# A change to a kernel

A Trainium2 kernel in raw Bass. Each change is traced through the code before it is run; then its result is given, and at the end why.

## The inputs

From the reference program:

~~~python
kernel_name = 'mk_conv_seq_d1_conv_nhwc128_r4_9134ee'
~~~

The reference program's inputs, by name, type and shape:

~~~text
x: float32 [8, 16, 128, 32]
L0_conv_g1: float32 [32]
L0_conv_b1: float32 [32]
L0_conv_qkv_w: float32 [32, 96]
L0_conv_qkv_b: float32 [96]
L0_conv_rpb: float32 [441, 4]
L0_conv_proj_w: float32 [32, 32]
L0_conv_proj_b: float32 [32]
L0_conv_g2: float32 [32]
L0_conv_b2: float32 [32]
L0_conv_fc1_w: float32 [32, 128]
L0_conv_fc1_b: float32 [128]
L0_conv_fc2_w: float32 [128, 32]
L0_conv_fc2_b: float32 [32]
~~~

## The kernel

This version passes the check below. Parts that the changes do not touch are left out, as marked.

~~~python
from contextlib import ExitStack
import concourse.bass as bass
from concourse import mybir
B, H, W, C = 8, 16, 128, 32
HEADS, HD = 4, 8
WH, WW, SHIFT = 4, 32, 2
TOK = WH * WW
GW = W // WW
NG = H // WH
WPI = GW * NG
F = 4 * C
IMG = WPI * C
SCALE = HD ** -0.5
EPS = 1e-5
SLOT_PARTS = ((0, 0, 0, 1, 2, 1), (2, 1, 0, 0, 0, 1))
HIGH, MID, LOW = 0, 1, 2
AUX = 6
NBUF = 3
ROW = GW * 2 * NG * TOK
PAIRS = B * WPI // 2
PPI = WPI // 2
GROUPS = PAIRS // 2
OCTETS = PAIRS // 4
LEAD = 4
AV_LAG = 2
NPROB = 4
_WIDTHS = dict(g1=1, b1=1, qkb=2, qks=1, colscale=128, wqk=256, ident=128,
# ... lines 28 to 32 left out
NPCOL = _at
PSPLIT = PCOL["g2"][0]
def swin_kernel(nc, x, params, rel_i_in, rel_j_in, aux_in, scratch, out):
    fp32, bf16 = mybir.dt.float32, mybir.dt.bfloat16
    ALU, ACT, AX = mybir.AluOpType, mybir.ActivationFunctionType, mybir.AxisListType
    with ExitStack() as ctx:
        def sb(name, shape, dt=fp32):
            return ctx.enter_context(nc.sbuf_tensor(name, shape, dt))
        def sem(name):
            return ctx.enter_context(nc.semaphore(name))
        def two(name):
            return [sem(name + "0"), sem(name + "1")]
        X = sb("X", [128, B * IMG])
        par = sb("par", [128, NPCOL])
        def P(name):
            lo, hi = PCOL[name]
            return par[:, lo:hi]
# ... lines 50 to 72 left out
        xc = sb("xc", [128, 2, IMG])
        sq = sb("sq", [128, 2, IMG])
        yn = sb("yn", [128, 2, IMG])
        yT = sb("yT", [128, 2, 512])
        yT2 = sb("yT2", [128, B, 512])
# ... lines 78 to 83 left out
        rec = sb("rec", [128, 32])
        onorm = sb("onorm", [128, 256])
        onT = sb("onT", [128, 256])
        mT2 = sb("mT2", [128, 512])
        res = sb("res", [128, 2, IMG])
        hT = [t[:, 2, :].bitcast(fp32) for t in (q_rows, k_rows)]
        def psum(name, cols):
            return ctx.enter_context(nc.psum_tensor(name, [128, cols], fp32))
        ps1, ps2, pq = psum("ps1", 1024), psum("ps2", 1024), psum("pq", 1024)
        pav, pch = psum("pav", 512), psum("pch", 512)
        Q0, Q1 = pq[:, 0:512], pq[:, 512:1024]
        FC1 = (ps1, pq, ps2)
        d_x = [sem(f"d_x{b}") for b in range(B)]
        d_par, d_reli, d_relj = two("d_par"), sem("d_reli"), sem("d_relj")
        d_aux = [sem(f"d_aux{i}") for i in range(NBUF)]
        d_scr = [sem("d_scr_hi"), sem("d_scr_mid"), sem("d_scr_lo")]
        d_first = two("d_first")
        d_qk = [sem(f"d_qk{i}") for i in range(NBUF)]
        d_m = two("d_m")
        d_out = two("d_out")
        zero_q, zero_k, va_ready, half_ready = sem("zero_q"), sem("zero_k"), sem("va_ready"), sem("half_ready")
        w_ready, b_ps, b_ready, pb_ps, pb_ready = (sem("w_ready"), sem("b_ps"), sem("b_ready"), sem("pb_ps"),
                                                   sem("pb_ready"))
        ident_ready, reli_ready = sem("ident_ready"), sem("reli_ready")
        relj_hi, relj_rest, relj_mid, relj_ready = sem("relj_hi"), sem("relj_rest"), sem("relj_mid"), sem("relj_ready")
        sum_done, mean_done, xc_done, sq_done = two("sum_done"), two("mean_done"), two("xc_done"), two("sq_done")
        vsum_done, var_done, rstd_done, yn_done = two("vsum_done"), two("var_done"), two("rstd_done"), two("yn_done")
        yTp_done = two("yTp_done")
        yT_done, yT2_done, xpb_done = sem("yT_done"), sem("yT2_done"), sem("xpb_done")
# ... lines 113 to 116 left out
        s2_done, exp_done, av_done = sem("s2_done"), sem("exp_done"), sem("av_done")
# ... lines 118 to 120 left out
        fc1_done, gelu_done, fc2_done = sem("fc1_done"), sem("gelu_done"), sem("fc2_done")
        mT2_done, mlp_done, res_done = sem("mT2_done"), sem("mlp_done"), sem("res_done")
        block = ctx.enter_context(nc.Block())
        def after(eng, s, count):
            if count > 0:
                eng.wait_ge(s, count)
        def first_norm(n):
            return (1, 0) if n == 1 else (0, max(n - 1, 0))
        def second_norm(m):
            return 1, m + 1
        def img(b):
            return X[:, b * IMG:(b + 1) * IMG]
        def per_window(t):
            return t.rearrange("p (n c) -> p n c", c=C)
        def gather_first(eng, part, qk, half):
            eng.wait_ge(d_scr[part], 16)
            eng.wait_ge((zero_q, zero_k)[qk], 1)
            for s in range(6):
                if SLOT_PARTS[qk][s] == part:
                    dst = (q_rows, k_rows)[qk][s:128:8, 0, :].rearrange("p (a n) -> p a n", a=GW)
                    src = scratch[0, part, qk].rearrange("a e n -> e a n")
                    eng.dma_start(dst[:, 2 * half:2 * half + 2], src[:, 2 * half:2 * half + 2]) \
                        .then_inc(d_first[half], 16)
        def window_rows(P_, hh, wi):
            at = ((P_ % PPI // 2 * 2 + hh) * NG + 2 * (P_ % 2) + wi) * TOK
            return slice(at, at + TOK)
        def gathered(n):
            return 16 * (13 * (n // NBUF) + (12 if n % NBUF else 0))
        FIRST = -LEAD
        @block.sync
        def _(sp):
# ... lines 152 to 155 left out
            def aux_rows(i):
                sp.wait_ge(zero_q, i + 1)
                sp.dma_start(q_rows[AUX:128:8, i, :].bitcast(fp32), aux_in[0]).then_inc(d_aux[i], 16)
                sp.wait_ge(zero_k, i + 1)
                sp.dma_start(k_rows[AUX:128:8, i, :].bitcast(fp32), aux_in[1]).then_inc(d_aux[i], 16)
# ... lines 161 to 166 left out
            def scatter(n, part):
                if n > 2:
                    sp.wait_ge(d_qk[(n - 2) % NBUF], gathered(n - 2))
                if n == 2:
                    for half in range(2):
                        sp.wait_ge(d_first[half], 192)
                sp.wait_ge((hi_done, mid_done, lo_done)[part], 2 * n + 2)
                sp.dma_start(scratch[n % 2, part].rearrange("a b e n -> (a b e) n"),
                             parts[:, n % 2, part, :, :].rearrange("p a n -> p (a n)")).then_inc(d_scr[part], 16)
            def gather(n, part, qk):
                sp.wait_ge(d_scr[part], 16 * (n + 1))
                if n >= NBUF:
                    sp.wait_ge(s2_done, PPI * (n - NBUF + 1))
                else:
                    sp.wait_ge((zero_q, zero_k)[qk], n + 1)
                for s in range(6):
                    if SLOT_PARTS[qk][s] == part:
                        dst = (q_rows, k_rows)[qk][s:128:8, n % NBUF, :].rearrange("p (a n) -> p a n", a=GW)
                        src = scratch[n % 2, part, qk].rearrange("a e n -> e a n")
                        sp.dma_start(dst, src).then_inc(d_qk[n % NBUF], 16)
            def clear_max(n):
                sp.wait_ge(s2_done, PPI * (n - NBUF + 1))
                dst = q_rows[AUX:128:32, n % NBUF, :].bitcast(fp32)
                sp.dma_start(dst, aux_in[0, 0:1, :].to_broadcast([4, ROW // 2])).then_inc(d_qk[n % NBUF], 16)
            def send_max(k):
                b, wx = k // GW, k % GW
                for at, t, done in ((AUX, m_hi, mhi_done), (AUX + 32, m_mid, mmid_done)):
                    sp.wait_ge(done, k + 1)
                    sp.dma_start(q_rows[at:128:64, b % NBUF, wx * 1024:(wx + 1) * 1024],
                                 t[:, k % 2, :]).then_inc(d_m[k % 2], 16)
# ... lines 197 to 203 left out
            for p in range(FIRST, PAIRS):
# ... lines 205 to 213 left out
                if s == 1 and b + 4 < B:
                    sp.dma_start(img(b + 4), x[:, (b + 4) * IMG:(b + 5) * IMG]).then_inc(d_x[b + 4], 16)
                if n < B:
                    if s == 3 and n >= NBUF:
                        clear_max(n)
                    if s == 4:
                        scatter(n, HIGH)
                    if s == 5:
                        scatter(n, MID)
                        gather(n, HIGH, 0)
                    if s == 6:
                        scatter(n, LOW)
                        gather(n, HIGH, 1)
                    if s == 7:
                        gather(n, MID, 0)
                        gather(n, MID, 1)
            for m in range(B):
                sp.wait_ge(res_done, m + 1)
                sp.dma_start(out[:, m * IMG:(m + 1) * IMG], res[:, m % 2, :]).then_inc(d_out[m % 2], 16)
            for i in range(2):
                sp.wait_ge(d_out[i], 16 * (B // 2))
        @block.gpsimd
        def _(pool):
            pool.memset(q_rows[:, 0, :].bitcast(fp32), 0.0).then_inc(zero_q, 1)
            pool.memset(neghalf[:], -0.5).then_inc(half_ready, 1)
            pool.memset(va[:], 0.0).then_inc(va_ready, 1)
            pool.wait_ge(va_ready, 1)
            pool.memset(va[:, :, 16:].rearrange("p a (n c) -> p a n c", c=32)[:, :, :, HD:HD + 1],
                        1.0).then_inc(va_ready, 1)
            pool.wait_ge(half_ready, 1)
            def center(t, n):
                i, seq = t
                pool.wait_ge(mean_done[i], seq + 1)
                after(pool, yn_done[i], seq)
                pool.tensor_tensor(per_window(xc[:, i, :]), per_window(img(n)),
                                   mean[:, i, :].unsqueeze(2).to_broadcast([128, WPI, C]),
                                   ALU.subtract).then_inc(xc_done[i], 1)
            def power(t):
                i, seq = t
                pool.wait_ge(var_done[i], seq + 1)
                after(pool, yn_done[i], seq)
                pool.tensor_tensor(rstd[:, i, :], var[:, i, :], neghalf[:], ALU.pow).then_inc(rstd_done[i], 1)
            def scale(t):
                i, seq = t
                pool.wait_ge(rstd_done[i], seq + 1)
                pool.wait_ge(xc_done[i], seq + 1)
                after(pool, yTp_done[i], seq)
                pool.tensor_tensor(per_window(yn[:, i, :]), per_window(xc[:, i, :]),
                                   rstd[:, i, :].unsqueeze(2).to_broadcast([128, WPI, C]),
                                   ALU.mult).then_inc(yn_done[i], 1)
            def low_part(n, hh):
                pool.wait_ge(mid_done, 2 * n + hh + 1)
                after(pool, d_scr[LOW], 16 * (n - 1))
                pool.tensor_tensor(parts[:, n % 2, LOW, hh, :], rest[:, hh, :], parts[:, n % 2, MID, hh, :],
                                   ALU.subtract).then_inc(lo_done, 1)
            def add_proj_bias(b):
                pool.wait_ge(pb_ready, 1)
                pool.wait_ge(xc_done[first_norm(b)[0]], first_norm(b)[1] + 1)
                pool.tensor_tensor(per_window(img(b)), per_window(img(b)),
                                   pb[:].unsqueeze(1).to_broadcast([128, WPI, C]), ALU.add).then_inc(xpb_done, 1)
            power(first_norm(0))
            power(first_norm(1))
            for n in range(2):
                for hh in range(2):
                    low_part(n, hh)
            pool.memset(q_rows[:, 1, :].bitcast(fp32), 0.0).then_inc(zero_q, 1)
            center(first_norm(2), 2)
            power(first_norm(2))
            scale(first_norm(2))
            pool.memset(q_rows[:, 2, :].bitcast(fp32), 0.0).then_inc(zero_q, 1)
            for p in range(0, PAIRS + 1):
                b, s = p // PPI, p % PPI
                n = b + 2
                if s == 0 and 0 <= b - 2 < B:
                    scale(second_norm(b - 2))
                if s == 2 and b < B:
                    add_proj_bias(b)
                if s == 2 and b + 3 < B:
                    center(first_norm(b + 3), b + 3)
                if s == 2 and n < B:
                    low_part(n, 0)
                if s == 4 and b + 3 < B:
                    power(first_norm(b + 3))
                if s == 5 and n < B:
                    low_part(n, 1)
                if s == 5 and 0 <= b - 1 < B:
                    center(second_norm(b - 1), b - 1)
                if s == 6 and b + 3 < B:
                    scale(first_norm(b + 3))
                if s == 7 and 0 <= b - 1 < B:
                    power(second_norm(b - 1))
            i, seq = second_norm(B - 1)
            pool.wait_ge(xc_done[i], seq + 1)
            pool.wait_ge(vsum_done[i], seq)
            pool.tensor_tensor(sq[:, i, :], xc[:, i, :], xc[:, i, :], ALU.mult).then_inc(sq_done[i], 1)
            power(second_norm(B - 1))
            scale(second_norm(B - 1))
        @block.vector
        def _(dve):
            dve.memset(k_rows[:, 0, :].bitcast(fp32), 0.0).then_inc(zero_k, 1)
            def means(t, n):
                i, seq = t
                after(dve, xc_done[i], seq)
                dve.tensor_reduce(ssum[:, i, :], per_window(img(n)), AX.X, ALU.add).then_inc(sum_done[i], 1)
                dve.wait_ge(sum_done[i], seq + 1)
                dve.tensor_scalar(mean[:, i, :], ssum[:, i, :], 1.0 / C, None, ALU.mult).then_inc(mean_done[i], 1)
            def variances(t):
                i, seq = t
                dve.wait_ge(sq_done[i], seq + 1)
                after(dve, rstd_done[i], seq)
                dve.tensor_reduce(vsum[:, i, :], per_window(sq[:, i, :]), AX.X, ALU.add).then_inc(vsum_done[i], 1)
                dve.wait_ge(vsum_done[i], seq + 1)
                dve.tensor_scalar(var[:, i, :], vsum[:, i, :], 1.0 / C, EPS, ALU.mult, ALU.add).then_inc(var_done[i], 1)
            def center(t, n):
                i, seq = t
                dve.wait_ge(mean_done[i], seq + 1)
                after(dve, yn_done[i], seq)
                dve.tensor_tensor(per_window(xc[:, i, :]), per_window(img(n)),
                                  mean[:, i, :].unsqueeze(2).to_broadcast([128, WPI, C]),
                                  ALU.subtract).then_inc(xc_done[i], 1)
            def scale(t):
                i, seq = t
                dve.wait_ge(rstd_done[i], seq + 1)
                dve.tensor_tensor(per_window(yn[:, i, :]), per_window(xc[:, i, :]),
                                  rstd[:, i, :].unsqueeze(2).to_broadcast([128, WPI, C]),
                                  ALU.mult).then_inc(yn_done[i], 1)
            def remainder(n, hh, src):
                after(dve, lo_done, 2 * (n - 1) + hh + 1)
                dve.wait_ge(hi_done, 2 * n + hh + 1)
                dve.scalar_tensor_tensor(rest[:, hh, :], src, qk_bias[:, hh:hh + 1], parts[:, n % 2, HIGH, hh, :],
                                         ALU.add, ALU.subtract).then_inc(rest_done, 1)
            def row_max(j):
                k = j // 2
                if j % 2 == 0:
                    after(dve, mT_done, k - 1)
                dve.wait_ge(s1_done, j + 1)
                dst = negm[:, k % 2].rearrange("p (a g) -> p a g", g=NG)[:, :, 2 * (j % 2):2 * (j % 2) + 2]
                dve.tensor_reduce(dst, ps1[:].rearrange("p (a u n) -> p a u n", u=2, n=TOK), AX.X, ALU.max,
                                  negate=True).then_inc(max_done, 1)
            def middle_max(k):
                dve.wait_ge(mhi_done, k + 1)
                after(dve, d_m[k % 2], 32 * (k // 2))
                dve.tensor_tensor(m_mid[:, k % 2, :], Q1[0:16, 0:TOK], m_hi[:, k % 2, :],
                                  ALU.subtract).then_inc(mmid_done, 1)
            def normalize(q):
                dve.wait_ge(otok_done, q + 1)
                o = pch[:].rearrange("p (n c) -> p n c", c=16)
                after(dve, on_done, q)
                dve.reciprocal(rec[:].unsqueeze(2), o[:, :, HD:HD + 1]).then_inc(rec_done, 1)
                dve.wait_ge(rec_done, q + 1)
                dve.tensor_tensor(onorm[:].rearrange("p (n d) -> p n d", d=HD), o[:, :, 0:HD],
                                  rec[:].unsqueeze(2).to_broadcast([128, 32, HD]), ALU.mult).then_inc(on_done, 1)
            def add_attention(q):
                dve.wait_ge(proj_done, q + 1)
                dve.wait_ge(xpb_done, q // 2 + 1)
                xs = img(q // 2).rearrange("p (g t c) -> p t g c", g=NG, t=GW)[:, 2 * (q % 2):2 * (q % 2) + 2]
                dve.tensor_tensor(xs, xs, pch[:, 0:256].rearrange("p (t g c) -> p t g c", t=2, g=NG),
                                  ALU.add).then_inc(x2_done, 1)
            def mlp_out(m):
                dve.wait_ge(fc2_done, m + 1)
                after(dve, mlp_done, m)
                dve.tensor_scalar(mT2[:], pav[:], P("fc2b"), None, ALU.add).then_inc(mT2_done, 1)
            def add_residual(m):
                dve.wait_ge(mlp_done, m + 1)
                after(dve, d_out[m % 2], 16 * (m // 2))
                dve.tensor_tensor(res[:, m % 2, :], pch[:], img(m), ALU.add).then_inc(res_done, 1)
            dve.wait_ge(d_x[0], 16)
            means(first_norm(0), 0)
            center(first_norm(0), 0)
            dve.wait_ge(d_par[0], 16)
            dve.tensor_tensor(wqk_c[:].rearrange("p (a n) -> p a n", a=2), P("wqk").rearrange("p (a n) -> p a n", a=2),
                              P("colscale").unsqueeze(1).to_broadcast([128, 2, 128]), ALU.mult).then_inc(w_ready, 1)
            dve.wait_ge(w_ready, 1)
            dve.tensor_scalar(wqk[:], wqk_c[:], P("g1"), None, ALU.mult).then_inc(w_ready, 1)
            variances(first_norm(0))
            dve.wait_ge(d_x[1], 16)
            means(first_norm(1), 1)
            center(first_norm(1), 1)
            dve.wait_ge(b_ps, 1)
            dve.scalar_tensor_tensor(qk_bias[:], P("qkb"), P("qks"), ps1[:, 0:2], ALU.mult,
                                     ALU.add).then_inc(b_ready, 1)
            dve.wait_ge(b_ready, 1)
            scale(first_norm(0))
            variances(first_norm(1))
            dve.wait_ge(d_par[1], 16)
            dve.tensor_copy(b1wide[:], P("b1").to_broadcast([128, 128])).then_inc(w_ready, 1)
            dve.tensor_scalar(wv[:], P("wv"), P("g1"), None, ALU.mult).then_inc(w_ready, 1)
            remainder(0, 0, pch[:])
            remainder(0, 1, pav[:])
            scale(first_norm(1))
            dve.tensor_scalar(w1[:], P("w1"), P("g2"), None, ALU.mult).then_inc(w_ready, 1)
            dve.memset(k_rows[:, 1, :].bitcast(fp32), 0.0).then_inc(zero_k, 1)
            dve.wait_ge(b_ps, 2)
            dve.tensor_scalar(v_bias[:], ps1[:, 128:256], P("vb"), None, ALU.add).then_inc(b_ready, 1)
            dve.tensor_tensor(f_bias[:], ps1[:, 256:257], P("fc1b"), ALU.add).then_inc(b_ready, 1)
            for hh in range(2):
                remainder(1, hh, ps2[:, 512 * hh:512 * (hh + 1)])
            dve.wait_ge(pb_ps, 1)
            dve.tensor_tensor(pb[:], ps1[:, 512:512 + C], P("pb"), ALU.add).then_inc(pb_ready, 1)
            def relj_remainder(a):
                dve.wait_ge(relj_hi, a + 1)
                dve.scalar_tensor_tensor(relj32[:, 1024 * a:1024 * (a + 1)], relj_b[:, 1024 * a:1024 * (a + 1)],
                                         P("rsel")[0:96, 0:1], relj32[:, 1024 * a:1024 * (a + 1)], ALU.mult,
                                         ALU.add).then_inc(relj_rest, 1)
            def relj_low(a):
                dve.wait_ge(relj_mid, a + 1)
                dve.scalar_tensor_tensor(relj_b[:, 1024 * a:1024 * (a + 1)], relj_b[:, 1024 * a:1024 * (a + 1)],
                                         P("rsel")[0:96, 1:2], relj32[:, 1024 * a:1024 * (a + 1)], ALU.mult,
                                         ALU.add).then_inc(relj_ready, 1)
            relj32 = prob[0:96, 2:4, :].rearrange("p a n -> p (a n)")
            relj_b = rel_j[0:96].rearrange("p c e h n -> p (c e h n)")
# ... lines 425 to 431 left out
            def copy_oT(q):
                dve.wait_ge(av_done, 4 * q + 4)
                dve.wait_ge(otok_done, q)
                dve.tensor_copy(oT[:], pav[:]).then_inc(oT_done, 1)
            def copy_onT(q):
                dve.wait_ge(onTp_done, q + 1)
                dve.wait_ge(proj_done, q)
                dve.tensor_copy(onT[:], pch[:, 0:256]).then_inc(onT_done, 1)
            for p in range(FIRST, PAIRS):
                b, s = p // PPI, p % PPI
                n = b + 2
                if p % 4 == 0 and 0 <= (p - 8) // 4 < OCTETS:
                    add_attention((p - 8) // 4)
                if s == 1 and 3 <= b + 3 < B:
                    dve.wait_ge(d_x[b + 3], 16)
                    means(first_norm(b + 3), b + 3)
                if p % 4 == 2 and 0 <= (p - 6) // 4 < OCTETS:
                    normalize((p - 6) // 4)
                if p >= 0 and n < B and s in (2, 4):
                    remainder(n, s // 2 - 1, Q0)
                if s == 4 and 0 <= b - 1 < B:
                    dve.wait_ge(x2_done, 2 * b)
                    means(second_norm(b - 1), b - 1)
                if s == 5 and 3 <= b + 3 < B:
                    variances(first_norm(b + 3))
                if s == 7 and 0 <= b - 1 < B:
                    variances(second_norm(b - 1))
                if p % 2 == 0 and 0 <= (p + 2) // 2 < GROUPS:
                    middle_max((p + 2) // 2)
                if 0 <= p + LEAD < PAIRS:
                    row_max(p + LEAD)
                if p == 1:
                    dve.memset(k_rows[:, 2, :].bitcast(fp32), 0.0).then_inc(zero_k, 1)
            add_attention(OCTETS - 2)
            copy_oT(OCTETS - 1)
            normalize(OCTETS - 1)
            copy_onT(OCTETS - 1)
            mlp_out(0)
            add_attention(OCTETS - 1)
            dve.wait_ge(x2_done, OCTETS)
            means(second_norm(B - 1), B - 1)
            center(second_norm(B - 1), B - 1)
            add_residual(0)
            mlp_out(1)
            variances(second_norm(B - 1))
            add_residual(1)
            for m in range(2, B):
                mlp_out(m)
                add_residual(m)
        @block.scalar
        def _(act):
            def square(t):
                i, seq = t
                act.wait_ge(xc_done[i], seq + 1)
                after(act, vsum_done[i], seq)
                act.activation(sq[:, i, :], xc[:, i, :], ACT.Square).then_inc(sq_done[i], 1)
            def copy_yT(n, src):
                i, seq = first_norm(n)
                act.wait_ge(yTp_done[i], seq + 1)
                after(act, vp_done, n - 1)
                act.activation(yT[:, n % 2, :], src, ACT.Copy).then_inc(yT_done, 1)
            def copy_yT2(m, src):
                i, seq = second_norm(m)
                act.wait_ge(yTp_done[i], seq + 1)
                act.activation(yT2[:, m, :], src, ACT.Copy).then_inc(yT2_done, 1)
            def high_part(n, hh, src):
                act.wait_ge(qk_done, 2 * n + hh + 1)
                after(act, d_scr[HIGH], 16 * (n - 1))
                act.activation(parts[:, n % 2, HIGH, hh, :], src, ACT.Identity,
                               bias=qk_bias[:, hh:hh + 1]).then_inc(hi_done, 1)
            def middle_part(n, hh):
                act.wait_ge(rest_done, 2 * n + hh + 1)
                after(act, d_scr[MID], 16 * (n - 1))
                act.activation(parts[:, n % 2, MID, hh, :], rest[:, hh, :], ACT.Copy).then_inc(mid_done, 1)
            def values(n):
                act.wait_ge(vp_done, n + 1)
                after(act, av_done, PPI * (n - 1))
                act.activation(va[:, n % 2, 16:].rearrange("p (n c) -> p n c", c=32)[:, :, 0:HD],
                               Q0.rearrange("p (n c) -> p n c", c=HD), ACT.Copy).then_inc(va_done, 1)
            def high_max(k):
                act.wait_ge(mT_done, k + 1)
                after(act, d_m[k % 2], 32 * (k // 2))
                act.activation(m_hi[:, k % 2, :], Q1[0:16, 0:TOK], ACT.Copy).then_inc(mhi_done, 1)
            def exponential(j):
                act.wait_ge(s2_done, j + 1)
                after(act, av_done, j - NPROB + 1)
                act.activation(prob[:, j % NPROB, :], ps2[:], ACT.Exp).then_inc(exp_done, 1)
            def gelu(m, half):
                act.wait_ge(fc1_done, 2 * m + half + 1)
                after(act, fc2_done, m - 1)
                act.activation(hT[m % 2][:, 1024 * half:1024 * (half + 1)], FC1[(2 * m + half) % 3][:], ACT.Gelu,
                               bias=f_bias[:]).then_inc(gelu_done, 1)
            act.dma_start(par[:, 0:PSPLIT], params[:, 0:PSPLIT]).then_inc(d_par[0], 16)
            relj32 = prob[0:96, 2:4, :].rearrange("p a n -> p (a n)")
# ... lines 526 to 561 left out
            for p in range(FIRST, PAIRS):
# ... lines 563 to 571 left out
                if p % 4 == 3 and 0 <= (p - 7) // 4 < OCTETS:
                    q = (p - 7) // 4
                    act.wait_ge(onTp_done, q + 1)
                    after(act, proj_done, q)
                    act.activation(onT[:], pch[:, 0:256], ACT.Copy).then_inc(onT_done, 1)
                if s == 5 and 1 <= b + 1 < B:
                    values(b + 1)
# ... lines 579 to 581 left out
                    copy_yT2(B - 3, Q0)
                if p % 4 == 1 and 0 <= (p - 5) // 4 < OCTETS:
                    q = (p - 5) // 4
                    act.wait_ge(av_done, 4 * q + 4)
                    after(act, otok_done, q)
                    act.activation(oT[:], pav[:], ACT.Copy).then_inc(oT_done, 1)
                if p % 2 == 0 and 0 <= (p + 2) // 2 < GROUPS:
                    high_max((p + 2) // 2)
                if 0 <= p < PAIRS:
                    exponential(p)
                if s == 3 and 3 <= b + 3 < B:
                    square(first_norm(b + 3))
                if s == 6 and 0 <= b - 1 < B:
                    square(second_norm(b - 1))
            for m in range(B):
                if m >= B - 2:
                    copy_yT2(m, pch[:])
                gelu(m, 0)
                gelu(m, 1)
        @block.tensor
        def _(pe):
            def transpose_first(n, dst):
                i, seq = first_norm(n)
                pe.wait_ge(yn_done[i], seq + 1)
                for g in range(NG):
                    mm = pe.transpose(dst[:, 128 * g:128 * (g + 1)], yn[:, i, 128 * g:128 * (g + 1)], P("ident"))
                mm.then_inc(yTp_done[i], 1)
            def transpose_second(m, dst):
                i, seq = second_norm(m)
                pe.wait_ge(yn_done[i], seq + 1)
                for g in range(NG):
                    mm = pe.transpose(dst[:, 128 * g:128 * (g + 1)], yn[:, i, 128 * g:128 * (g + 1)], P("ident"))
                mm.then_inc(yTp_done[i], 1)
            def project_qk(n, hh, dst):
                pe.wait_ge(yT_done, n + 1)
                pe.matmul(dst, wqk[:, 128 * hh:128 * (hh + 1)], yT[:, n % 2, :], start=True,
                          stop=True).then_inc(qk_done, 1)
            def project_v(n):
                for g in range(NG):
                    mm = pe.matmul(Q0[:, 128 * g:128 * (g + 1)], yT[:, n % 2, 128 * g:128 * (g + 1)], wv[:],
                                   start=True, stop=True)
                mm.then_inc(vp_done, 1)
            def transpose_max(k):
                pe.wait_ge(max_done, 2 * k + 2)
                if k:
                    pe.wait_ge(mmid_done, k)
                else:
                    pe.wait_ge(yT_done, 2)
                pe.transpose(Q1[0:16, 0:TOK], negm[:, k % 2, :], P("ident")).then_inc(mT_done, 1)
            def bias_s1(j):
                after(pe, max_done, j)
                for e in range(2):
                    for c in range(GW):
                        pe.matmul(ps1[32 * c:32 * (c + 1), 512 * e:512 * (e + 1)], ident_b[:, 32 * c:32 * (c + 1)],
                                  rel_i[:, e].unsqueeze(2).to_broadcast([128, 2, 2, TOK]), start=True, stop=False)
            def scores_s1(j):
                b = j // PPI
                if b == 0 and j % 4 == 0:
                    pe.wait_ge(d_first[j // 4], 192)
                if j % PPI == 0 and b < NBUF:
                    pe.wait_ge(d_aux[b], 32)
                if j % PPI == 0 and b:
                    pe.wait_ge(d_qk[b % NBUF], gathered(b))
                for hh in range(2):
                    for wi in range(2):
                        rows = window_rows(j, hh, wi)
                        at = 256 * hh + 128 * wi
                        for e in range(2):
                            mm = pe.matmul(ps1[:, 512 * e + at:512 * e + at + TOK],
                                           q_rows[64 * e:64 * e + 64, b % NBUF, rows],
                                           k_rows[64 * e:64 * e + 64, b % NBUF, rows],
                                           start=False, stop=hh == 1 and wi == 1)
                mm.then_inc(s1_done, 1)
            def bias_s2(j):
                if j == 0:
                    pe.wait_ge(rest_done, 4)
                    pe.wait_ge(relj_ready, 1)
                    pe.wait_ge(ident_ready, 2)
                after(pe, exp_done, j)
                for e in range(2):
                    for c in range(GW):
                        pe.matmul(ps2[32 * c:32 * (c + 1), 512 * e:512 * (e + 1)], id3_b[0:96, :],
                                  rel_j[0:96, c, e].unsqueeze(2).to_broadcast([96, 2, 2, TOK]),
                                  start=True, stop=False)
            def scores_s2(j):
                b, k = j // PPI, j // 2
                if j % 2 == 0:
                    pe.wait_ge(d_m[k % 2], 32 * (k // 2 + 1))
                for hh in range(2):
                    for wi in range(2):
                        rows = window_rows(j, hh, wi)
                        at = 256 * hh + 128 * wi
                        for e in range(2):
                            mm = pe.matmul(ps2[:, 512 * e + at:512 * e + at + TOK],
                                           k_rows[64 * e:64 * e + 64, b % NBUF, rows],
                                           q_rows[64 * e:64 * e + 64, b % NBUF, rows],
                                           start=False, stop=hh == 1 and wi == 1)
                mm.then_inc(s2_done, 1)
            def weighted_values(j):
                b = j // PPI
                if j % PPI == 0:
                    pe.wait_ge(va_done, b + 1)
                if j % 4 == 0:
                    after(pe, oT_done, j // 4)
                if j == 0:
                    pe.wait_ge(rest_done, 2)
                pe.wait_ge(exp_done, j + 1)
                for wi in range(2):
                    g, wx = 2 * (j % 2) + wi, j % PPI // 2
                    for h in range(HEADS):
                        at = 16 * (1 - wi) + ((g * GW + wx) * HEADS + h) * 32
                        src = (h % 2) * 512 + (h // 2) * 256 + wi * 128
                        mm = pe.matmul(pav[32 * h:32 * (h + 1), 128 * (j % 4):128 * (j % 4 + 1)],
                                       va[:, b % 2, at:at + 32], prob[:, j % NPROB, src:src + 128],
                                       start=wi == 0, stop=wi == 1)
                mm.then_inc(av_done, 1)
            def fc1(m):
                pe.wait_ge(yT2_done, m + 1)
                if m == 0:
                    pe.wait_ge(max_done, PAIRS)
                    pe.wait_ge(mmid_done, GROUPS)
                    pe.wait_ge(yT2_done, B - 2)
                else:
                    pe.wait_ge(gelu_done, 2 * m - 1)
                if m == 1:
                    pe.wait_ge(exp_done, PAIRS)
                for wx in range(GW):
                    bank = FC1[(2 * m + wx // 2) % 3][:, 512 * (wx % 2):512 * (wx % 2 + 1)]
                    mm = pe.matmul(bank, w1[32 * wx:32 * (wx + 1), :], yT2[32 * wx:32 * (wx + 1), m, :], start=True,
                                   stop=True)
                    if wx % 2 == 1:
                        mm.then_inc(fc1_done, 1)
            def fc2(m):
                pe.wait_ge(gelu_done, 2 * m + 2)
                if m == 0:
                    pe.wait_ge(oT_done, OCTETS)
                else:
                    pe.wait_ge(mT2_done, m)
                for wx in range(GW):
                    mm = pe.matmul(pav[32 * wx:32 * (wx + 1), :], P("w2"), hT[m % 2][:, 512 * wx:512 * (wx + 1)],
                                   start=True, stop=True)
                mm.then_inc(fc2_done, 1)
            def transpose_out(m):
                pe.wait_ge(mT2_done, m + 1)
                if m == 0:
                    pe.wait_ge(x2_done, OCTETS)
                after(pe, res_done, m)
                if m in (3, 5):
                    pe.wait_ge(yT2_done, B - 1 if m == 3 else B)
                for g in range(NG):
                    mm = pe.transpose(pch[:, 128 * g:128 * (g + 1)], mT2[:, 128 * g:128 * (g + 1)], P("ident"))
                mm.then_inc(mlp_done, 1)
            pe.wait_ge(w_ready, 1)
            for hh in range(2):
                mm = pe.matmul(ps1[:, hh:hh + 1], wqk_c[:, 128 * hh:128 * (hh + 1)], P("b1"), start=True, stop=True)
            mm.then_inc(b_ps, 1)
            transpose_first(0, Q0)
            pe.wait_ge(w_ready, 2)
            project_qk(0, 0, pch[:])
            project_qk(0, 1, pav[:])
            transpose_first(1, Q1)
            pe.wait_ge(w_ready, 4)
            pe.wait_ge(b_ready, 1)
            pe.matmul(ps1[:, 128:256], P("wv"), b1wide[:], start=True, stop=True)
            pe.matmul(ps1[:, 256:257], P("w1")[0:32, :], P("b2")[0:32, :], start=True, stop=True).then_inc(b_ps, 1)
            project_qk(1, 0, ps2[:, 0:512])
            project_qk(1, 1, ps2[:, 512:1024])
            project_v(0)
            pe.wait_ge(b_ready, 2)
            pe.matmul(ps1[:, 512:512 + C], v_bias[:], P("wpb"), start=True, stop=True).then_inc(pb_ps, 1)
            pe.wait_ge(reli_ready, 1)
            pe.wait_ge(ident_ready, 1)
            pe.wait_ge(b_ready, 3)
            pe.wait_ge(pb_ready, 1)
            def tokens_first(q):
                pe.wait_ge(oT_done, q + 1)
                after(pe, x2_done, q)
                for u in range(4):
                    mm = pe.transpose(pch[:, 128 * u:128 * (u + 1)], oT[:, 128 * u:128 * (u + 1)], P("ident"))
                mm.then_inc(otok_done, 1)
            def channels_first(q):
                pe.wait_ge(on_done, q + 1)
                for t in range(2):
                    mm = pe.transpose(pch[:, 128 * t:128 * (t + 1)], onorm[:, 128 * t:128 * (t + 1)], P("ident"))
                mm.then_inc(onTp_done, 1)
            def project_out(q):
                pe.wait_ge(onT_done, q + 1)
                for t in range(2):
                    mm = pe.matmul(pch[:, 128 * t:128 * (t + 1)], onT[:, 128 * t:128 * (t + 1)], P("wp"),
                                   start=True, stop=True)
                mm.then_inc(proj_done, 1)
            for p in range(FIRST, PAIRS):
                b, s = p // PPI, p % PPI
# ... lines 775 to 791 left out
                if s == 5 and 1 <= b + 1 < B:
                    if n < B:
                        pe.wait_ge(rest_done, 2 * n + 2)
                    else:
                        pe.wait_ge(yT2_done, b - 2)
                    project_v(b + 1)
                if s == 7 and 0 <= b - 2 < B - 3:
                    pe.wait_ge(va_done, min(b + 2, B))
                    transpose_second(b - 2, Q0)
                if p == PAIRS - 5:
                    pe.wait_ge(yT2_done, B - 3)
                    transpose_second(B - 3, Q0)
                if 0 <= p - AV_LAG < PAIRS:
                    weighted_values(p - AV_LAG)
                if 0 <= p < PAIRS:
                    bias_s2(p)
                if p % 2 == 0 and 0 <= (p + 2) // 2 < GROUPS:
                    transpose_max((p + 2) // 2)
                if 0 <= p + LEAD < PAIRS:
                    bias_s1(p + LEAD)
                if 0 <= p < PAIRS:
                    scores_s2(p)
                if 0 <= p + LEAD < PAIRS:
                    scores_s1(p + LEAD)
            fc1(0)
            project_out(OCTETS - 2)
            weighted_values(PAIRS - 2)
            weighted_values(PAIRS - 1)
            fc1(1)
            tokens_first(OCTETS - 1)
            fc2(0)
            channels_first(OCTETS - 1)
            project_out(OCTETS - 1)
            fc1(2)
            transpose_out(0)
            fc2(1)
            fc1(3)
            transpose_out(1)
            fc2(2)
            fc1(4)
            transpose_out(2)
            pe.wait_ge(res_done, 3)
            transpose_second(B - 2, pch)
            fc2(3)
            fc1(5)
            transpose_out(3)
            fc2(4)
            fc1(6)
            transpose_out(4)
            pe.wait_ge(res_done, 5)
            transpose_second(B - 1, pch)
            fc2(5)
            fc1(7)
            transpose_out(5)
            fc2(6)
            transpose_out(6)
            fc2(7)
            transpose_out(7)
def _to_tokens(x):
    import numpy as np
    x = np.roll(x, (-SHIFT, -SHIFT), axis=(1, 2))
    x = x.reshape(B, NG, WH, GW, WW, C).transpose(2, 4, 0, 1, 3, 5)
    return np.ascontiguousarray(x.reshape(TOK, B * IMG))
def _from_tokens(y):
    import numpy as np
    y = y.reshape(WH, WW, B, NG, GW, C).transpose(2, 3, 0, 4, 1, 5).reshape(B, H, W, C)
    return np.ascontiguousarray(np.roll(y, (SHIFT, SHIFT), axis=(1, 2)))
def _pack(p):
    import numpy as np
    a = np.zeros((128, NPCOL), np.float32)
    def put(name, v):
        lo, hi = PCOL[name]
        a[:, lo:hi] = v
    def part(name):
        lo, hi = PCOL[name]
        return a[:, lo:hi]
    for n, k in (("g1", "g1"), ("b1", "b1"), ("g2", "g2"), ("b2", "b2"), ("fc2b", "fc2_b")):
        put(n, np.tile(p[k], GW)[:, None])
    put("fc1b", p["fc1_b"][:, None])
    scale = np.repeat([SCALE, 1.0], 64).astype(np.float32)
    put("qks", scale[:, None])
    put("colscale", scale[None, :])
    put("vb", np.tile(p["qkv_b"][2 * C:], GW)[:, None])
    put("pb", p["proj_b"][None, :])
    put("ident", np.eye(128, dtype=np.float32))
    put("w1", np.tile(p["fc1_w"], (GW, 1)))
    put("w2", p["fc2_w"])
    put("id3", np.tile(np.eye(32, dtype=np.float32), (4, 1)))
# ... lines 880 to 891 left out
    for wx in range(GW):
# ... lines 893 to 899 left out
def _rel(rpb):
    import numpy as np
    t = rpb.T.reshape(2, 2, 2 * WH - 1, 2 * WW - 1)
    y, xx = np.divmod(np.arange(TOK), WW)
    dy, dx = y[:, None] - y[None, :] + WH - 1, xx[:, None] - xx[None, :] + WW - 1
    full = t[:, :, dy, dx]
    by_i = full.transpose(2, 1, 0, 3)
    by_j = full.transpose(3, 1, 0, 2)
    by_j = by_j.reshape(GW, 32, 2, 2, TOK).transpose(1, 0, 2, 3, 4)
    return [np.ascontiguousarray(by_i.reshape(TOK, 512)), np.ascontiguousarray(by_j.reshape(32, 2048))]
# ... lines 910 to 915 left out
    for wx in range(GW):
# ... lines 917 to 924 left out
    both = np.stack([q, k]).reshape(2, 16, ROW)
# ... lines 926 to 928 left out
def kernel(**inputs):
# ... lines 930 to 936 left out
    ins = [nc.dram_tensor(k, v.shape, mybir.dt.float32, kind="ExternalInput").ap() for k, v in arrays.items()]
    scratch = nc.dram_tensor("slots", (2, 3, 2, GW, 16, 1024), mybir.dt.bfloat16, kind="Internal").ap()
    out = nc.dram_tensor("y_tok", (TOK, B * IMG), mybir.dt.float32, kind="ExternalOutput").ap()
# ... lines 940 to 943 left out
~~~

## The check

Each version is built for the chip and then run in the instruction-level simulator with its race detector on. The run must end, and the outputs must be finite and agree with the reference within bounds. A version can fail by a data race, a semaphore race, a deadlock, NaN or inf, wrong values, a read of memory that it has not written, or a refusal by the build. The simulator fills memory that was never written with NaN and refuses most reads of bytes that still belong to an earlier tile.

## Change 1, to the kernel above

~~~diff
--- before.py
+++ after.py
@@ -93,6 +93,10 @@
         pav, pch = psum("pav", 512), psum("pch", 512)
         Q0, Q1 = pq[:, 0:512], pq[:, 512:1024]
         FC1 = (ps1, pq, ps2)
+        def mlp_home(m, lo):
+            return pav if m < B - 1 else (Q1 if lo else Q0)
+        def out_home(lo):
+            return pav if lo else pch
         d_x = [sem(f"d_x{b}") for b in range(B)]
         d_par, d_reli, d_relj = two("d_par"), sem("d_reli"), sem("d_relj")
         d_aux = [sem(f"d_aux{i}") for i in range(NBUF)]
@@ -227,11 +231,15 @@
                     if s == 7:
                         gather(n, MID, 0)
                         gather(n, MID, 1)
-            for m in range(B):
+            for m in range(B - 1):
                 sp.wait_ge(res_done, m + 1)
                 sp.dma_start(out[:, m * IMG:(m + 1) * IMG], res[:, m % 2, :]).then_inc(d_out[m % 2], 16)
-            for i in range(2):
-                sp.wait_ge(d_out[i], 16 * (B // 2))
+            for half in range(2):
+                sp.wait_ge(res_done, B + half)
+                sp.dma_start(out[:, (B - 1) * IMG + 256 * half:(B - 1) * IMG + 256 * (half + 1)],
+                             res[:, 1, 256 * half:256 * (half + 1)]).then_inc(d_out[1], 16)
+            sp.wait_ge(d_out[0], 16 * (B // 2))
+            sp.wait_ge(d_out[1], 16 * (B // 2 + 1))
         @block.gpsimd
         def _(pool):
             pool.memset(q_rows[:, 0, :].bitcast(fp32), 0.0).then_inc(zero_q, 1)
@@ -284,7 +292,7 @@
             for p in range(0, PAIRS + 1):
                 b, s = p // PPI, p % PPI
                 n = b + 2
-                if s == 0 and 0 <= b - 2 < B:
+                if s == 0 and 0 <= b - 2 < B - 2:
                     scale(second_norm(b - 2))
                 if s == 2 and b < B:
                     add_proj_bias(b)
@@ -296,7 +304,7 @@
                     power(first_norm(b + 3))
                 if s == 5 and n < B:
                     low_part(n, 1)
-                if s == 5 and 0 <= b - 1 < B:
+                if s == 5 and 0 <= b - 1 < B - 2:
                     center(second_norm(b - 1), b - 1)
                 if s == 6 and b + 3 < B:
                     scale(first_norm(b + 3))
@@ -369,14 +377,23 @@
                 xs = img(q // 2).rearrange("p (g t c) -> p t g c", g=NG, t=GW)[:, 2 * (q % 2):2 * (q % 2) + 2]
                 dve.tensor_tensor(xs, xs, pch[:, 0:256].rearrange("p (t g c) -> p t g c", t=2, g=NG),
                                   ALU.add).then_inc(x2_done, 1)
-            def mlp_out(m):
-                dve.wait_ge(fc2_done, m + 1)
+            def mlp_out(m, lo=0, hi=512):
+                dve.wait_ge(fc2_done, m + 1 + lo // 256)
                 after(dve, mlp_done, m)
-                dve.tensor_scalar(mT2[:], pav[:], P("fc2b"), None, ALU.add).then_inc(mT2_done, 1)
-            def add_residual(m):
-                dve.wait_ge(mlp_done, m + 1)
+                dve.tensor_scalar(mT2[:, lo:hi], mlp_home(m, lo)[:, lo:hi], P("fc2b"), None, ALU.add).then_inc(mT2_done, 1)
+            def add_residual(m, lo=0, hi=512):
+                dve.wait_ge(mlp_done, m + 1 + lo // 256)
                 after(dve, d_out[m % 2], 16 * (m // 2))
-                dve.tensor_tensor(res[:, m % 2, :], pch[:], img(m), ALU.add).then_inc(res_done, 1)
+                dve.tensor_tensor(res[:, m % 2, lo:hi], out_home(lo)[:, lo:hi], img(m)[:, lo:hi], ALU.add).then_inc(res_done, 1)
+            def copy_yT2(m, src):
+                i, seq = second_norm(m)
+                dve.wait_ge(yTp_done[i], seq + 1)
+                dve.tensor_copy(yT2[:, m, :], src).then_inc(yT2_done, 1)
+            def square(t):
+                i, seq = t
+                dve.wait_ge(xc_done[i], seq + 1)
+                after(dve, vsum_done[i], seq)
+                dve.tensor_tensor(sq[:, i, :], xc[:, i, :], xc[:, i, :], ALU.mult).then_inc(sq_done[i], 1)
             dve.wait_ge(d_x[0], 16)
             means(first_norm(0), 0)
             center(first_norm(0), 0)
@@ -452,10 +469,16 @@
                 if s == 4 and 0 <= b - 1 < B:
                     dve.wait_ge(x2_done, 2 * b)
                     means(second_norm(b - 1), b - 1)
+                    if b == B - 1:
+                        center(second_norm(b - 1), b - 1)
+                        square(second_norm(b - 1))
+                        variances(second_norm(b - 1))
                 if s == 5 and 3 <= b + 3 < B:
                     variances(first_norm(b + 3))
-                if s == 7 and 0 <= b - 1 < B:
+                if s == 7 and 0 <= b - 1 < B - 2:
                     variances(second_norm(b - 1))
+                if s == 7 and b == B - 1:
+                    scale(second_norm(b - 1))
                 if p % 2 == 0 and 0 <= (p + 2) // 2 < GROUPS:
                     middle_max((p + 2) // 2)
                 if 0 <= p + LEAD < PAIRS:
@@ -463,21 +486,28 @@
                 if p == 1:
                     dve.memset(k_rows[:, 2, :].bitcast(fp32), 0.0).then_inc(zero_k, 1)
             add_attention(OCTETS - 2)
+            copy_yT2(B - 2, ps2[:, 0:512])
             copy_oT(OCTETS - 1)
             normalize(OCTETS - 1)
+            mlp_out(0)
             copy_onT(OCTETS - 1)
-            mlp_out(0)
             add_attention(OCTETS - 1)
             dve.wait_ge(x2_done, OCTETS)
             means(second_norm(B - 1), B - 1)
             center(second_norm(B - 1), B - 1)
+            mlp_out(1)
             add_residual(0)
-            mlp_out(1)
             variances(second_norm(B - 1))
             add_residual(1)
-            for m in range(2, B):
+            for m in range(2, B - 1):
                 mlp_out(m)
                 add_residual(m)
+                if m == B - 4:
+                    copy_yT2(B - 1, ps2[:, 0:512])
+            for half in range(2):
+                mlp_out(B - 1, 256 * half, 256 * (half + 1))
+            for half in range(2):
+                add_residual(B - 1, 256 * half, 256 * (half + 1))
         @block.scalar
         def _(act):
             def square(t):
@@ -591,11 +621,9 @@
                     exponential(p)
                 if s == 3 and 3 <= b + 3 < B:
                     square(first_norm(b + 3))
-                if s == 6 and 0 <= b - 1 < B:
+                if s == 6 and 0 <= b - 1 < B - 2:
                     square(second_norm(b - 1))
             for m in range(B):
-                if m >= B - 2:
-                    copy_yT2(m, pch[:])
                 gelu(m, 0)
                 gelu(m, 1)
         @block.tensor
@@ -704,7 +732,7 @@
                 else:
                     pe.wait_ge(gelu_done, 2 * m - 1)
                 if m == 1:
-                    pe.wait_ge(exp_done, PAIRS)
+                    pe.wait_ge(yT2_done, B - 1)
                 for wx in range(GW):
                     bank = FC1[(2 * m + wx // 2) % 3][:, 512 * (wx % 2):512 * (wx % 2 + 1)]
                     mm = pe.matmul(bank, w1[32 * wx:32 * (wx + 1), :], yT2[32 * wx:32 * (wx + 1), m, :], start=True,
@@ -717,19 +745,19 @@
                     pe.wait_ge(oT_done, OCTETS)
                 else:
                     pe.wait_ge(mT2_done, m)
-                for wx in range(GW):
-                    mm = pe.matmul(pav[32 * wx:32 * (wx + 1), :], P("w2"), hT[m % 2][:, 512 * wx:512 * (wx + 1)],
-                                   start=True, stop=True)
-                mm.then_inc(fc2_done, 1)
-            def transpose_out(m):
-                pe.wait_ge(mT2_done, m + 1)
+                parts_of = ((0, 512),) if m < B - 1 else ((0, 256), (256, 512))
+                for lo, hi in parts_of:
+                    for wx in range(GW):
+                        mm = pe.matmul(mlp_home(m, lo)[32 * wx:32 * (wx + 1), lo:hi], P("w2"),
+                                       hT[m % 2][:, 512 * wx + lo:512 * wx + hi], start=True, stop=True)
+                    mm.then_inc(fc2_done, 1)
+            def transpose_out(m, first=0, last=NG):
+                pe.wait_ge(mT2_done, m + 1 + first // 2)
                 if m == 0:
                     pe.wait_ge(x2_done, OCTETS)
                 after(pe, res_done, m)
-                if m in (3, 5):
-                    pe.wait_ge(yT2_done, B - 1 if m == 3 else B)
-                for g in range(NG):
-                    mm = pe.transpose(pch[:, 128 * g:128 * (g + 1)], mT2[:, 128 * g:128 * (g + 1)], P("ident"))
+                for g in range(first, last):
+                    mm = pe.transpose(out_home(128 * first)[:, 128 * g:128 * (g + 1)], mT2[:, 128 * g:128 * (g + 1)], P("ident"))
                 mm.then_inc(mlp_done, 1)
             pe.wait_ge(w_ready, 1)
             for hh in range(2):
@@ -801,6 +829,8 @@
                 if p == PAIRS - 5:
                     pe.wait_ge(yT2_done, B - 3)
                     transpose_second(B - 3, Q0)
+                if p == PAIRS - 2:
+                    fc1(0)
                 if 0 <= p - AV_LAG < PAIRS:
                     weighted_values(p - AV_LAG)
                 if 0 <= p < PAIRS:
@@ -813,40 +843,40 @@
                     scores_s2(p)
                 if 0 <= p + LEAD < PAIRS:
                     scores_s1(p + LEAD)
-            fc1(0)
             project_out(OCTETS - 2)
             weighted_values(PAIRS - 2)
+            pe.wait_ge(exp_done, PAIRS)
+            transpose_second(B - 2, ps2)
             weighted_values(PAIRS - 1)
+            tokens_first(OCTETS - 1)
             fc1(1)
-            tokens_first(OCTETS - 1)
             fc2(0)
             channels_first(OCTETS - 1)
+            fc1(2)
             project_out(OCTETS - 1)
-            fc1(2)
+            fc2(1)
             transpose_out(0)
-            fc2(1)
             fc1(3)
             transpose_out(1)
             fc2(2)
             fc1(4)
             transpose_out(2)
-            pe.wait_ge(res_done, 3)
-            transpose_second(B - 2, pch)
             fc2(3)
             fc1(5)
             transpose_out(3)
             fc2(4)
             fc1(6)
             transpose_out(4)
-            pe.wait_ge(res_done, 5)
-            transpose_second(B - 1, pch)
+            pe.wait_ge(gelu_done, 2 * (B - 2))
+            transpose_second(B - 1, ps2)
             fc2(5)
+            transpose_out(5)
             fc1(7)
-            transpose_out(5)
             fc2(6)
             transpose_out(6)
             fc2(7)
-            transpose_out(7)
+            for half in range(2):
+                transpose_out(B - 1, 2 * half, 2 * half + 2)
 def _to_tokens(x):
     import numpy as np
     x = np.roll(x, (-SHIFT, -SHIFT), axis=(1, 2))
~~~

### Trace

1. Hunks (B=8, PPI=8, PAIRS=64, GROUPS=32, OCTETS=16, FC1=(ps1,pq,ps2)).
- Helpers: `mlp_home` gives pav, or Q0/Q1 for image 7; `out_home` gives pch or pav.
- SP: image 7 is stored in halves; waits `res_done` 8, 9; `d_out[1]` to 80.
- Pool: `scale` is kept for m<6 and `center` for m<6.
- DVE: ranged `mlp_out` and `add_residual`; new `copy_yT2` and `square`; centre, square, variances (p=60) and scale (p=63) of image 6; tail reordered; `copy_yT2(6)` and `(7)` read ps2[:,0:512].
- ACT: `square` is kept for m<6; `copy_yT2(6,7)` removed.
- PE: `fc1(1)` waits `yT2_done` 7; fc2 and transpose_out(7) are split; the `yT2_done` waits in transpose_out are dropped; `fc1(0)` moves to p=62; transpose_second(6,7) go to ps2.

2. Can `fc1(0)` at p=62 proceed? It needs `max_done` 64 (row_max(63), DVE p=59), `mmid_done` 32 (middle_max(31), p=60) and `yT2_done` 6. The `copy_yT2(5, Q0)` condition is left out; its transpose is at PE p=59, and it precedes the exponentials in ACT's loop body. All are reachable. Writes go to ps1 and pq, whose readers row_max, middle_max and copy_yT2(5) are covered by those three waits.

3. Is hT[0] free for gelu(0)? `hT[0]` is q_rows slot 2, and image 5 (5%3=2) last uses it. gelu(0) follows exponential(63) on ACT, which waited on `s2_done` 64, so it is covered.

4. Slot-1 norm of image 6, `second_norm(6)=(1,7)`.
- DVE p=60: means; `center` waits `yn_done[1]`≥7, given by Pool scale(m=5, seq 6) at p=56. `xc_done[1]` reaches 8. square waits `vsum_done[1]`≥7 from variances(5) at p=55, and `sq_done[1]` reaches 8. variances waits `rstd_done[1]`≥7.
- Pool `power(6)` at p=63 waits `var_done[1]` 8 and gives `rstd_done[1]`=8.
- Counts are unchanged, one increment per image.

5. DVE `scale` lacks the `after(pool, yTp_done[i], seq)` that Pool's version had. Does the p=63 write of yn[:,1] race transpose_second(5), the read at PE p=59?
- DVE middle_max(31) at p=60 waits `mhi_done` 32. high_max(31) waited `mT_done` 32, raised by transpose_max(31) at PE p=60.
- The Trainium skill's TensorE page states that matmuls, transposes being such, complete in program order, so the p=59 transposes are done. That closes it.
- The read of xc is ordered through rstd←var←vsum←sq←`xc_done`.

6. Pool tail for image 7: waits `xc_done[1]` 9 and `vsum_done[1]` 8, then power; scale waits `yTp_done[1]`≥8, given by transpose_second(6). DVE center(7) waits `yn_done[1]`≥8, its own scale(6). All are consistent.

7. transpose_second(6) into ps2[:,0:512]. `pe.wait_ge(exp_done, PAIRS)` covers exponential(63). DVE `copy_yT2(6)` waits `yTp_done[1]` 8. Can its increment of `yT2_done` overtake ACT's sixth? It comes after transpose_second(6), which PE issues after `fc1(0)` waited `yT2_done` 6, so the increments are ordered. `fc1(1)` writes FC1[2]=ps2 and waits `yT2_done` 7, which guards the copy.

8. Deadlock in the tail?
- PE: project_out(14) needs onT(14) from ACT p=63.
- DVE scale(6) at p=63 needs only Pool.
- DVE then runs add_attention(14), copy_yT2(6), copy_oT(15), normalize(15), mlp_out(0), copy_onT(15).
- PE runs tokens_first(15) (needs `oT_done` 16, `x2_done` 15), fc1(1), fc2(0), channels_first(15), fc1(2), project_out(15), fc2(1), transpose_out(0). mlp_out(0) needs fc2(0), already issued.
- fc2(1) needs `mT2_done` 1. mlp_out(1) waits `mlp_done` 1 from transpose_out(0), which needs `x2_done` 16, raised earlier on DVE.
- No cycle so far.

9. transpose_second(7) into ps2[:,0:512], after transpose_out(4). Users of ps2 are halves h with h%3=2: h=2,5,8,11,14. h=11 is fc1(5) half 1, read by gelu(5,1), the 12th `gelu_done`. The wait is `2*(B-2)`=12, which covers it. fc1(6) used h=12,13 (ps1, pq). fc1(7) writes h=14 into ps2 and waits `yT2_done` 8, the copy itself.

10. DVE `copy_yT2(7)` comes at m=4, after add_residual(4). It needs transpose_second(7), which needs `yn_done[1]` 9 from Pool and gelu 12. Both are available without later DVE work. PE fc2(5) needs `mT2_done` 5, given by mlp_out(4). transpose_out(5) needs mlp_out(5), which follows the copy. The order resolves.

11. The dropped `yT2_done` waits in transpose_out(3,5) guarded pch against the ACT copies. Those copies are gone, so pch is read there only by add_residual, guarded by `after(pe, res_done, m)`.

12. fc2(7) writes Q0[:,0:256], and Q1[:,256:512], which is pq columns 768..1023 in the second bank. The last pq reader is gelu(6,1), h=13; the wait `gelu_done` 16 covers it. `fc2_done` reaches 8, then 9. mlp_out(7,0) waits 8 and reads bank Q0 while PE may write bank Q1, a different bank. mlp_out(7,256) waits 9. Both wait `mlp_done` 7 before overwriting mT2. Shapes: [32,256] outputs, rhs 256 columns, each within one bank. DVE has one PSUM input and an SBUF pointer scalar, which is legal.

13. transpose_out(7) halves.
- First half: waits `mT2_done` 8 and `res_done` 7, writes pch[:,0:256].
- Second half: `out_home(256)`=pav, g=2,3, columns 256..511; waits `mT2_done` 9.
- The last pav reader is mlp_out(6), `mT2_done` 7, covered.
- add_residual waits `mlp_done` 8 (pch) and 9 (pav), so the banks differ from those PE writes concurrently. The columns match img(7)[:,lo:hi].
- res[:,1] waits `d_out[1]`≥48 (images 1, 3, 5).

14. Is `d_out[1]`≥48 ambiguous? The image 7 DMAs issue only after `res_done` 8. The second add_residual waits 48 again while the first half's DMA may be incrementing, but DVE already passed that threshold in the first half. The final count is 48+32=80=16·5, so only the full count is awaited. `d_out[0]`: images 0, 2, 4, 6 give 64.

15. Reordered neighbours.
- fc1(2) writes h=4,5 (pq, ps2) and waits `gelu_done` 3: pq was read by gelu 2, ps2 by gelu 3.
- fc2(1) before transpose_out(0) writes pav after `mT2_done` 1.
- gelu(2) overwrites hT[0] after `fc2_done` 1.
- mlp_out(0) reads pav while channels_first writes pch.
- gelu(1) writes k_rows slot 2 after all scores.
- gelu(7) waits `fc2_done` 6, unaffected by the split.

16. Do PE instructions in left-out loop lines at p=62 and 63 write Q0 after `fc1(0)`? Lines 775–791 are left out. Among the printed Q0 writers, `project_v` needs b+1<8 and `transpose_second` at s=7 needs b-2<5, so neither fires at b=7. transpose_max stops at p=60, so fc1(0)'s pq result stays intact.

17. Weighing. No certain fault follows from the printed lines. The riskiest new access is DVE scale(6) writing yn[:,1] without a `yTp_done` wait; it is closed by `dve.wait_ge(mhi_done, k + 1)` in middle_max(31) through `mT_done`. Next is the early fc1(0) into pq, closed by its three m==0 waits. The residual risk is a race or semaphore report on these transitive orders. The forecast is a pass.

Verdict before the run: it passes the check (chance of passing: 77 in 100).

### Result

The version passed the check. It also gave the right result on a Trainium2 chip.

## Why change 1 passed

A near version failed with a data race:

~~~text
PsumBankConflict: PSUM bank conflict (core 0): DVE READ(pav) and the earlier PE WRITE(pav) both use PSUM bank 6, partitions 0-31, and nothing orders them: the earlier instruction is PE instruction #2930 and engine DVE is only synchronized with PE instructions through #2929.
Prior Instruction I-5480 :  PE Matmult out=[dt.float32@pav_set+256:[[512, 32], [1, 256]]] in=[dt.float32@k_rows_set+4352:[[6144, 128], [1, 256]], dt.float32@par_set+972:[[1036, 128], [1, 32]]] start_tensor_calc=True stop_tensor_calc=True tile_size=(128, 32) tile_position=(0, 0) 
[cut]
~~~

From that version to this one:

~~~diff
--- before.py
+++ after.py
@@ -94,4 +94,8 @@
         Q0, Q1 = pq[:, 0:512], pq[:, 512:1024]
         FC1 = (ps1, pq, ps2)
+        def mlp_home(m, lo):
+            return pav if m < B - 1 else (Q1 if lo else Q0)
+        def out_home(lo):
+            return pav if lo else pch
         d_x = [sem(f"d_x{b}") for b in range(B)]
         d_par, d_reli, d_relj = two("d_par"), sem("d_reli"), sem("d_relj")
@@ -377,9 +381,9 @@
                 dve.wait_ge(fc2_done, m + 1 + lo // 256)
                 after(dve, mlp_done, m)
-                dve.tensor_scalar(mT2[:, lo:hi], pav[:, lo:hi], P("fc2b"), None, ALU.add).then_inc(mT2_done, 1)
+                dve.tensor_scalar(mT2[:, lo:hi], mlp_home(m, lo)[:, lo:hi], P("fc2b"), None, ALU.add).then_inc(mT2_done, 1)
             def add_residual(m, lo=0, hi=512):
                 dve.wait_ge(mlp_done, m + 1 + lo // 256)
                 after(dve, d_out[m % 2], 16 * (m // 2))
-                dve.tensor_tensor(res[:, m % 2, lo:hi], pch[:, lo:hi], img(m)[:, lo:hi], ALU.add).then_inc(res_done, 1)
+                dve.tensor_tensor(res[:, m % 2, lo:hi], out_home(lo)[:, lo:hi], img(m)[:, lo:hi], ALU.add).then_inc(res_done, 1)
             def copy_yT2(m, src):
                 i, seq = second_norm(m)
@@ -745,5 +749,5 @@
                 for lo, hi in parts_of:
                     for wx in range(GW):
-                        mm = pe.matmul(pav[32 * wx:32 * (wx + 1), lo:hi], P("w2"),
+                        mm = pe.matmul(mlp_home(m, lo)[32 * wx:32 * (wx + 1), lo:hi], P("w2"),
                                        hT[m % 2][:, 512 * wx + lo:512 * wx + hi], start=True, stop=True)
                     mm.then_inc(fc2_done, 1)
@@ -754,5 +758,5 @@
                 after(pe, res_done, m)
                 for g in range(first, last):
-                    mm = pe.transpose(pch[:, 128 * g:128 * (g + 1)], mT2[:, 128 * g:128 * (g + 1)], P("ident"))
+                    mm = pe.transpose(out_home(128 * first)[:, 128 * g:128 * (g + 1)], mT2[:, 128 * g:128 * (g + 1)], P("ident"))
                 mm.then_inc(mlp_done, 1)
             pe.wait_ge(w_ready, 1)
~~~

The weakest place is the split of image 7 into two halves of 256 columns. `mlp_out(B - 1, 0, 256)` waits `fc2_done` 8, which only the first half's last matmul raises, so VectorE reads while TensorE may still be writing the second half. The rule is on the Trainium skill's PSUM page: two engines in one bank and quadrant collide even on disjoint columns, and colliding reads return wrong data.

In the near version both halves of `fc2(7)` went to `pav`, whose 512 fp32 columns make one bank. The message shows this: the PE write is `pav_set+256` with 256 columns at `tile_position=(0, 0)`, the first matmul of the second half, #2930, and DVE is synchronized only through #2929. The DVE read is likely `mlp_out` of the first half.

`mlp_home` returns `Q1 if lo else Q0` for image 7, which places the halves in pq columns 0..255 and 768..1023, two banks; `gelu_done` 16 frees both. For m below 7, `pav` is written whole before the single `fc2_done` increment. `out_home` treats the output transposes alike: `pch` first, `pav` second, after `mT2_done` 9. Without it the first `add_residual` would share the `pch` bank with the second half's transposes (not run separately).

The trace in hindsight. Steps 12 and 13 decided it: DVE "reads bank Q0 while PE may write bank Q1, a different bank", and the output halves sit in `pch` and `pav`. Step 17 ranked the `yn[:,1]` write of DVE `scale` riskiest, while the near version failed at the bank split. Step 2 rested on the left-out condition of `copy_yT2(B - 3, Q0)`, and step 16 on left-out TensorE loop lines. Step 7's order of the `yT2_done` increments depends on step 2. The pass settles, for the simulator, the doubts about the transitive orders in steps 5 and 7 and the repeated `d_out[1]` wait in step 14.

To carry over. When a matmul or transpose output in PSUM is split into column halves, each with its own semaphore count so that a reader starts early, check which bank each half occupies. Disjoint columns of one bank and quadrant still collide with the writes of the later half.
